# A change to a kernel

A Trainium2 kernel in raw Bass. Each change is traced through the code before it is run; then its result is given, and at the end why.

## The inputs

The reference program's inputs, by name, type and shape:

~~~text
x: float32 [8, 256, 128]
ctx_1024: float32 [8, 1601, 128]
mask_BxS2_bf0: bool [8, 1601]
g_xattn: float32 [1]
g_ffn: float32 [1]
L0_xattn_Wq: float32 [128, 1024]
L0_xattn_bq: float32 [1024]
L0_xattn_Wk: float32 [128, 1024]
L0_xattn_bk: float32 [1024]
L0_xattn_Wv: float32 [128, 1024]
L0_xattn_bv: float32 [1024]
L0_xattn_Wo: float32 [1024, 128]
L0_xattn_bo: float32 [128]
L0_ffn_W1: float32 [8, 128, 512]
L0_ffn_b1: float32 [8, 512]
L0_ffn_W2: float32 [8, 512, 128]
L0_ffn_b2: float32 [8, 128]
L0_ffn_Wr: float32 [128, 8]
L0_ffn_br: float32 [8]
~~~

## The kernel

This version passes the check below. Parts that the changes do not touch are left out, as marked.

~~~python
import concourse.bass as bass
from concourse import mybir
from contextlib import ExitStack
fp32 = mybir.dt.float32
bf16 = mybir.dt.bfloat16
i32 = mybir.dt.int32
u8 = mybir.dt.uint8
ALU = mybir.AluOpType
ACT = mybir.ActivationFunctionType
AX = mybir.AxisListType
P = 128
B, S, D = 8, 256, 128
SK = 1601
H, DK = 16, 64
E, F = 8, 512
QT = S // P
NT = B * QT
PAIRS = H // 2
FC = F // P
# ... lines 20 to 24 left out
SCALE = DK ** -0.5
# ... lines 26 to 28 left out
RS_MAGIC = float(0x5F3759DF)
# ... lines 30 to 36 stand in the diff
RING = 8
EARLY = ((B - 1) * S - E * (P - 1) + P - 1) // P
# ... lines 39 to 45 stand in the diff
        self.engine, self.sem, self.base, self.n = engine, sem, 0, 0
# ... lines 47 to 49 left out
    def wait(self):
        self.engine.wait_ge(self.sem, self.base + self.n)
    def enter(self, turn, each):
# ... lines 53 to 58 left out
def wait(engine, sem, value):
    if not isinstance(value, int) or value > 0:
        engine.wait_ge(sem, value)
def flamingo_layer(nc, x, ctx_in, mask, g_attn, g_ffn, wq, bq, wk, bk, wv, bv, wo, bo, w1, b1, w2, b2, wr, br, out):
    ctx = ExitStack()
    with ctx:
        def sb(name, shape, dt=fp32):
            return ctx.enter_context(nc.sbuf_tensor(name, shape, dt))
        def pb(name):
            return ctx.enter_context(nc.psum_tensor(name, [P, 512], fp32))
# ... lines 69 to 76 stand in the diff
        xT, cT = in_T[:, 0:S], in_T[:, S:2 * S]
        q_T = sb("q_T", [P, PAIRS, S])
        k_T = sb("k_T", [P, PAIRS, S])
        v_nat = sb("v_nat", [P, QT, H * DK])
# ... lines 81 to 94 left out
        blind_col = sb("blind_col", [P, B, QT])
# ... lines 96 to 104 stand in the diff
        packs = sb("packs", [P, E, PACK])
        w1_s = packs[:, :, 0:F]
        w2_s = packs[:, :, W2_AT:PACK].rearrange("p e (c d) -> p e c d", c=FC)
        wr_s = sb("wr_s", [P, E])
        NB = 3 * PAIRS + E * FC
# ... lines 110 to 121 left out
        ident = sb("ident", [P, P])
        before = sb("before", [P, P], bf16)
# ... lines 124 to 156 left out
        next_row = sb("next_row", [P, E])
        region = sb("region", [P, E])
        pad_rows = sb("pad_rows", [P, PADS, ROW])
# ... lines 160 to 173 left out
        tile_expert = sb("tile_expert", [1, NTILES], i32)
        tile_row = sb("tile_row", [1, NTILES], i32)
        pad_at = sb("pad_at", [1, E], i32)
# ... lines 177 to 180 left out
        rest_all = sb("rest_all", [P, E, D])
# ... lines 182 to 190 stand in the diff
        ps_o = pb("ps_o")
# ... lines 192 to 200 left out
        ps_x = ps_s
        ps_h = ps_t
# ... lines 203 to 209 left out
        ld_bias, ld_small, ld_mask, ld_ffn = sem("ld_bias"), sem("ld_small"), sem("ld_mask"), sem("ld_ffn")
# ... lines 211 to 219 left out
        q_done, kv_done = sem("q_done"), sem("kv_done")
# ... lines 221 to 227 left out
        residual_ready = sem("residual_ready")
# ... lines 229 to 239 left out
                                                         sem("rest_ready"))
# ... lines 241 to 247 stand in the diff
        w1_ready, w2_ready, h_done, h_kept = sem("w1_ready"), sem("w2_ready"), sem("h_done"), sem("h_kept")
        y2_done, based, out_ready = sem("y2_done"), sem("based"), sem("out_ready")
        out_stored = [sem(f"out_stored{r}") for r in range(RING)]
        block = ctx.enter_context(nc.Block())
        @block.sync
        def _(sp):
# ... lines 254 to 259 left out
            sp.dma_start(wk_s[:, :], wk).then_inc(ld_wk, 16)
# ... lines 261 to 264 left out
            sp.dma_start(wv_s[:, :], wv).then_inc(ld_wv, 16)
            sp.dma_start(wq_s[:, :], wq).then_inc(ld_wq, 16)
# ... lines 267 to 273 left out
            sp.dma_start(x_nat[:, QT:NT, :], x[1:B].rearrange("b (t p) d -> p (b t) d", p=P)).then_inc(ld_x[1], 16)
# ... lines 275 to 281 left out
            sp.dma_start(w1_s, w1.rearrange("e d f -> d e f")).then_inc(ld_ffn, 16)
            for e in range(E):
                sp.dma_start(w2_s[:, e], w2[e].rearrange("(c p) d -> p c d", p=P)).then_inc(ld_ffn, 16)
            sp.dma_start(b2_s[:, :], b2).then_inc(ld_ffn, 16)
            with sp.Fori(1, B) as b:
                sp.wait_ge(ctx_sum_ready, b)
                sp.dma_start(ctx_buf[:, 0:FULL], ctx_in[bass.ds(b, 1), 0:FULL * P, :].rearrange(
                    "o (p j) d -> p (o j) d", p=P)).then_inc(ld_ctx, 16)
                sp.dma_start(ctx_buf[0:TAIL, FULL:FULL + 1], ctx_in[bass.ds(b, 1), FULL * P:SK, :].rearrange(
                    "o p d -> p o d")).then_inc(ld_ctx, 16)
# ... lines 292 to 298 stand in the diff
            sp.wait_ge(early_table_ready, 1)
# ... lines 300 to 305 stand in the diff
            for k in range(EARLY, RING):
                at = sp.value_load(tile_row[0:1, k:k + 1], min_val=0, max_val=PADROW)
                if k == EARLY:
                    sp.wait_ge(scattered, 16 * NT)
                sp.dma_start(tile_in[:, k], sorted_rows[bass.ds(at, P), :]).then_inc(tile_loaded[k], 16)
            with sp.Fori(1, NTILES // RING) as i:
                for r in range(RING):
                    at = sp.value_load(tile_row[0:1, bass.ds(i * RING + r, 1)], min_val=0, max_val=PADROW)
                    sp.wait_ge(out_stored[r], i * 16)
                    sp.dma_start(tile_in[:, r], sorted_rows[bass.ds(at, P), :]).then_inc(tile_loaded[r], 16)
        @block.gpsimd
        def _(pool):
# ... lines 318 to 339 left out
            g.iota(token_ids[:, :], pattern=[[P, NT]], base=0, channel_multiplier=1).then_inc(const_ready, 1)
# ... lines 341 to 343 left out
            g.memset(pad_rows[:, :, 2 * D:ROW].bitcast(i32), NOBODY).then_inc(const_ready, 1)
# ... lines 345 to 365 left out
            def sum_context(b):
                pool.wait_ge(ld_ctx, 32 * b + 32)
                g.tensor_tensor(ctx_buf[:, 0:6, :], ctx_buf[:, 0:6, :], ctx_buf[:, 6:12, :], ALU.add
                                ).then_inc(half_summed, 1)
                pool.wait_ge(half_summed, b + 1)
                g.tensor_tensor(ctx_buf[:, 9:12, :], ctx_buf[:, 0:3, :], ctx_buf[:, 3:6, :], ALU.add
                                ).then_inc(csum_ready, 1)
            def residual_of(b):
# ... lines 374 to 383 left out
                g.tensor_tensor(residual[:, :, :], residual[:, :, :], blind_y[:, :, :], ALU.add
                                ).then_inc(residual_ready, 1)
            def scatter(b):
                pool.wait_ge(slots_ready, b + 1)
                settle(pool)
                for t in range(QT):
                    g.indirect_dma_start(out=sorted_rows[:, :],
                                         out_offset=bass.IndirectOffsetOnAxis(ap=slot_i[:, t:t + 1], axis=0),
                                         in_=rows[:, t, :], in_offset=None).then_inc(scattered, 16)
            def batch(b, first=False, last=False):
                for j in range(PAIRS):
# ... lines 395 to 408 stand in the diff
            for j in range(SUMS):
# ... lines 410 to 413 left out
            batch(0, first=True)
# ... lines 415 to 426 stand in the diff
                settle(pool)
                g.indirect_dma_start(
                    out=out_rows, out_offset=bass.IndirectOffsetOnAxis(
# ... lines 430 to 437 stand in the diff
            with pool.Fori(0, TURNS) as i:
                for r in range(RING):
                    store(i * RING + EARLY + r, (EARLY + r) % RING)
            for r in range(RING):
                pool.wait_ge(out_stored[r], 16 * (TURNS + (r < EARLY)))
        @block.scalar
        def _(act):
# ... lines 445 to 450 left out
            def keep_inT(b):
                act.wait_ge(inT_done, b + 1)
                s.activation(in_T[:, :], ps_q[:, :], ACT.Copy).then_inc(inT_ready, 1)
            def keep_q(p, j, bank=ps_q):
                act.wait_ge(q_done, p + 1)
                s.activation(q_T[:, j, :], bank[:, 0:S], ACT.Identity,
                             bias=bias_T[:, j:j + 1]).then_inc(q_act, 1)
            def keep_kv(p, j, bank=ps_kv):
                act.wait_ge(kv_done, p + 1)
                s.activation(k_T[:, j, :], bank[:, 0:S], ACT.Identity,
                             bias=bias_T[:, PAIRS + j:PAIRS + j + 1]).then_inc(k_kept, 1)
                s.activation(v_nat[:, :, j * P:(j + 1) * P],
                             bank[:, S:2 * S].rearrange("p (t n) -> p t n", t=QT), ACT.Copy).then_inc(v_kept, 1)
            def keep_oT(b, p, j):
                act.wait_ge(pv_done, p + 1)
                wait(act, wo_done, b)
                s.activation(o_T[:, j, :], ps_o[:, 0:S], ACT.Identity,
                             bias=bias_T[:, 2 * PAIRS + j:2 * PAIRS + j + 1]).then_inc(oT_kept, 1)
            def exponential(p, h, slot):
# ... lines 470 to 472 left out
                for t, (lo, hi) in enumerate(((0, P), (P, W3))):
                    s.activation(prob[:, slot, lo:hi], masked[:, slot % 2, lo:hi], ACT.Exp,
                                 bias=neg_max[:, slot, t:t + 1], scale=-1.0,
                                 accum_out=row_sum[:, slot, t:t + 1]).then_inc(exp_done, 1)
            def keep_wvT(half):
                act.wait_ge(wvT_done, half + 1)
                s.activation(wv_T[:, half * (PAIRS // 2):(half + 1) * (PAIRS // 2), :],
                             ps_w[:, :].rearrange("p (c n) -> p c n", n=P), ACT.Copy).then_inc(wvT_kept, 1)
            def keep_wvo():
                act.wait_ge(wvo_done, 1)
                s.activation(wvo[:, :], ps_wvo, ACT.Copy).then_inc(wvo_kept, 1)
                s.activation(blind_col[:, :, :], ps_blind.rearrange("p (t b) -> p b t", t=QT), ACT.Copy
                             ).then_inc(blind_kept, 1)
            def keep_mean(b):
                act.wait_ge(mean_done, b + 1)
                s.activation(ctx_mean[:, :], ps_mean, ACT.Copy).then_inc(mean_kept, 1)
            def keep_y(b):
                act.wait_ge(y_done, b + 1)
                wait(act, residual_ready, b)
                s.activation(tg_mean[:, :], ps_y, ACT.Identity, scale=tg[:, 0:1]).then_inc(y_kept, 1)
            def keep_x2T(b):
                act.wait_ge(x2T_done, b + 1)
                s.activation(x2_T[:, :], ps_w[:, S:2 * S], ACT.Copy).then_inc(x2T_kept, 1)
            def batch(b, first=False, last=False):
# ... lines 497 to 503 stand in the diff
                            exponential(8 * b + j + AHEAD, h, (2 * (j + AHEAD) + h) % SLOTS)
# ... lines 505 to 509 left out
                    if first and 2 <= j < 4:
# ... lines 511 to 528 stand in the diff
                             ps_all[half][:, :].rearrange("p (e d) -> p e d", d=D), ACT.Copy).then_inc(rest_kept, 1)
            act.wait_ge(first_cT_done, 1)
            s.activation(cT, ps_s[0][:, 0:S], ACT.Copy).then_inc(first_cT_ready, 1)
            act.wait_ge(biasT_done, 1)
            s.activation(bias_T[:, :], ps_w[:, 0:NB], ACT.Copy).then_inc(biasT_ready, 1)
            act.wait_ge(biasT_ready, 1)
            for j in range(PAIRS):
                if j == X_AT:
                    act.wait_ge(inT_done, 1)
                    s.activation(xT, ps_s[1][:, 0:S], ACT.Copy).then_inc(inT_ready, 1)
# ... lines 539 to 548 left out
            with act.Fori(1, B - 1) as b:
                batch(b)
            batch(B - 1, last=True)
            def keep_tileT(tile, r):
                act.wait_ge(tileT_done, tile + 1)
                s.activation(tile_T[:, r % 2, :], ps_x[r % 2][:, 0:P], ACT.Copy).then_inc(tileT_kept, 1)
            def keep_hidden(tile, r):
# ... lines 556 to 579 stand in the diff
                    keep_x2T(B - 1)
            keep_tileT(EARLY, EARLY % RING)
            with act.Fori(0, TURNS) as i:
                for r in range(RING):
                    tile = i * RING + EARLY + r
                    keep_tileT(tile + 1, (EARLY + r + 1) % RING)
                    act.wait_ge(w1_ready, i * RING + r + 1)
                    keep_hidden(tile, (EARLY + r) % RING)
        @block.vector
        def _(dve):
# ... lines 590 to 619 left out
            def normalise_x(b):
                wait(dve, inT_done, b)
                for t in range(QT):
                    i = b * QT + t
                    v.tensor_scalar(x_norm[:, t, :], x_nat[:, bass.ds(i, 1), :], rstd[:, bass.ds(i, 1)],
                                    nmr[:, bass.ds(i, 1)], ALU.mult, ALU.add).then_inc(xnorm_ready, 1)
# ... lines 626 to 655 left out
            def second_norm(b, step, bank=ps_w):
                a, y, t_ = rs_a[:, 0:QT], rs_y[:, 0:QT], rs_t[:, 0:QT]
                if step == 0:
                    dve.wait_ge(wo_done, b + 1)
                    dve.wait_ge(residual_ready, b + 1)
                    wait(dve, scattered, 16 * QT * b)
                    for t in range(QT):
                        v.scalar_tensor_tensor(out=rows[:, t, 0:D], in0=bank[:, t * D:(t + 1) * D],
                                               scalar=tg[:, 0:1], in1=residual[:, t, :], op0=ALU.mult, op1=ALU.add
                                               ).then_inc(x2_ready, 1)
                    n.up(v.tensor_copy(rows[:, :, 2 * D].bitcast(i32), token_ids[:, bass.ds(b * QT, QT)]))
                elif step == 1:
                    dve.wait_ge(x2_ready, 2 * (b + 1))
                    for t in range(QT):
                        n.up(v.bn_stats(stats2[:, t, :], rows[:, t, 0:D]))
                elif step == 2:
                    n.wait()
                    settle(dve)
                    for t in range(QT):
                        n.up(v.bn_aggr(mv2[:, t, :], stats2[:, t, :]))
                elif step == 3:
                    n.wait()
                    n.up(v.tensor_scalar(a, mv2[:, :, 1], EPS, None, ALU.add))
                elif step < 14:
                    inverse_root_step(step - 4, a, y, t_, rstd2[:, :])
                elif step == 14:
                    n.wait()
                    n.up(v.scalar_tensor_tensor(out=nmr2[:, :], in0=mv2[:, :, 0], scalar=-1.0, in1=rstd2[:, :],
                                                op0=ALU.mult, op1=ALU.mult))
                elif step == 15:
                    n.wait()
                    for t in range(QT):
                        v.tensor_scalar(rows[:, t, D:2 * D], rows[:, t, 0:D], rstd2[:, t:t + 1], nmr2[:, t:t + 1],
                                        ALU.mult, ALU.add).then_inc(rows_ready, 1)
            def choose(b, step):
                number = e_less[:, None, :].to_broadcast([P, QT, E])
                if step == 0:
                    dve.wait_ge(logits_done, b + 1)
                    n.up(v.tensor_tensor(logits[:, :, :], ps_lg, br_all[:, None, :].to_broadcast([P, QT, E]), ALU.add))
                elif step == 1:
                    n.wait()
                    n.up(v.reduce_max(best[:, :], logits[:, :, :], AX.X))
                elif step == 2:
                    n.wait()
                    n.up(v.tensor_tensor(hit[:, :, :], logits[:, :, :], best[:, :, None].to_broadcast([P, QT, E]),
                                         ALU.is_equal))
                elif step == 3:
                    n.wait()
                    n.up(v.tensor_tensor(hit[:, :, :], hit[:, :, :], number, ALU.mult))
                elif step == 4:
                    n.wait()
                    n.up(v.tensor_reduce(pick[:, :], hit[:, :, :], AX.X, ALU.min))
                elif step == 5:
                    n.wait()
                    mine = pick[:, :, None].to_broadcast([P, QT, E])
                    v.tensor_tensor(choice_b[:, :, :], number, mine, ALU.is_equal).then_inc(choice_ready, 1)
                    n.up(v.tensor_tensor(choice[:, :, :], number, mine, ALU.is_equal))
            def place(b, step):
                if step == 0:
                    dve.wait_ge(rank_done, b + 1)
                    n.wait()
                    n.up(v.tensor_tensor(rank[:, :, :], ps_rk, next_row[:, None, :].to_broadcast([P, QT, E]), ALU.add))
                elif step == 1:
                    n.wait()
                    n.up(v.tensor_tensor(rank[:, :, :], rank[:, :, :], choice[:, :, :], ALU.mult))
                    n.up(v.tensor_tensor(next_row[:, :], next_row[:, :], ps_ct, ALU.add))
                elif step == 2:
                    n.wait()
                    n.up(v.reduce_sum(slot_f[:, :], rank[:, :, :], AX.X))
                elif step == 3:
                    n.wait()
                    v.tensor_copy(slot_i[:, :], slot_f[:, :]).then_inc(slots_ready, 1)
            def sum_context(b):
                dve.wait_ge(csum_ready, b + 1)
                wait(dve, mean_done, b)
                v.reduce_sum(ctx_sum[:, :], ctx_buf[:, 9:13, :].rearrange("p j d -> p d j"), AX.X
                             ).then_inc(ctx_sum_ready, 1)
            def bias_columns(step):
                b1_T = bias_T[:, 3 * PAIRS:NB].rearrange("p (e c) -> p e c", e=E)
                if step == 0:
                    n.up(v.tensor_scalar(relu_b1[:, :, :], b1_T, 0.0, None, ALU.max))
                    v.tensor_copy(packs[:, :, B1_AT:W2_AT], b1_T).then_inc(b1_ready, 1)
                else:
                    n.wait()
                    v.tensor_tensor(relu_col[:, :, :, :], relu_b1[:, :, :, None].to_broadcast([P, E, FC, E]),
                                    eye[:, :, None, :].to_broadcast([P, E, FC, E]), ALU.mult).then_inc(col_ready, 1)
# ... lines 742 to 758 left out
            def expert_and_jump(k0, k1):
                n.up(v.reduce_sum(tab_f[:, 1, k0:k1], jumped[:, 0:k1 - k0, :], AX.X))
                n.up(v.tensor_scalar(tile_expert[:, k0:k1], tab_f[:, 0, k0:k1], float(E - 1), None, ALU.min))
            def first_rows(k0, k1):
                n.up(v.scalar_tensor_tensor(out=tab_f[:, 1, k0:k1], in0=tile_f[:, 0:k1 - k0], scalar=float(P),
                                            in1=tab_f[:, 1, k0:k1], op0=ALU.mult, op1=ALU.add))
# ... lines 765 to 771 stand in the diff
                    n.up(v.tensor_scalar(jump[:, :], tiles_e[:, :], -float(P), float(CAP), ALU.mult, ALU.add))
                elif step == 2:
                    passed_by(0, EARLY)
                    n.up(v.tensor_tensor(before_e[:, :], tiles_e[:, :], tiles_to[:, :], ALU.subtract))
                elif step == 3:
                    jumps_of(0, EARLY)
                    n.up(v.tensor_scalar(before_e[:, :], before_e[:, :], float(EARLY), None, ALU.add))
                elif step == 4:
                    expert_and_jump(0, EARLY)
                    n.up(v.scalar_tensor_tensor(out=early_e[:, 0:E], in0=before_e[:, :], scalar=0.0,
                                                in1=tiles_e[:, :], op0=ALU.max, op1=ALU.min))
                elif step == 5:
                    first_rows(0, EARLY)
                    n.up(v.tensor_tensor(jump_late[:, :], early_e[:, 1:E + 1], early_e[:, 0:E], ALU.subtract))
                    n.up(v.tensor_scalar(start_late[:, :], early_e[:, 0:1], float(P), None, ALU.mult))
                elif step == 6:
                    n.up(v.tensor_scalar(tile_row[:, 0:EARLY], tab_f[:, 1, 0:EARLY], float(PADROW), None, ALU.min))
                    n.up(v.tensor_scalar(jump_late[:, :], jump_late[:, :], float(P), float(CAP), ALU.mult, ALU.add))
                elif step == 7:
                    v.engine_nop().then_inc(early_table_ready, 1)
            def late_table(step):
# ... lines 793 to 809 left out
                elif step == 7:
                    n.up(v.tensor_scalar(tile_row[:, EARLY:NTILES], tab_f[:, 1, EARLY:NTILES], start_late[0:1, 0:1],
# ... lines 812 to 817 stand in the diff
                    if here < 3 * (B - 2):
                        if here % 3 == 1:
                            norm_stats(2 + here // 3)
                        if here % 3 == 2:
                            norm_sums(2 + here // 3)
                    if 20 <= here < 32:
                        norm_scales(2 * QT, NT, here - 20)
                    if 40 <= here < 42:
                        bias_columns(here - 40)
                    if here == 19:
                        sum_context(0)
# ... lines 829 to 851 stand in the diff
                    ahead = not (last and j >= PAIRS - AHEAD)
# ... lines 853 to 916 left out
            with dve.Fori(1, B - 1) as b:
                n.enter(b - 1, PER_BATCH)
                batch(b)
                n.leave(B - 2)
# ... lines 921 to 933 stand in the diff
                                       ).then_inc(based, 1)
            def finish(tile, r):
                dve.wait_ge(y2_done, tile + 1)
# ... lines 937 to 984 stand in the diff
                    expert = expert_of(tile + 1)
# ... lines 986 to 992 stand in the diff
        def _(pe):
            t_ = nc.tensor
            def mm(out_, lhsT, rhs, start=True, stop=True, loose=False):
                return t_.matmul(out_, lhsT, rhs, start=start, stop=stop, skip_group_check=loose)
# ... lines 997 to 1011 left out
            def project_q(b, j):
# ... lines 1013 to 1018 left out
                mm(ps_q[:, 0:S], wq_s[:, j * P:(j + 1) * P], xT).then_inc(q_done, 1)
            def keys_and_values(j, bank, first=False):
# ... lines 1021 to 1026 left out
                last.then_inc(kv_done, 1)
# ... lines 1028 to 1079 left out
            def norm_transposes(b, upto):
                pe.wait_ge(rows_ready, 2 * b + 2)
                wait(pe, y_kept, upto)
                for t in range(QT):
                    last = t_.transpose(ps_w[:, S + t * P:S + (t + 1) * P], rows[:, t, D:2 * D], ident[:, :])
                last.then_inc(x2T_done, 1)
            def router(b):
                pe.wait_ge(x2T_kept, b + 1)
                for t in range(QT):
                    last = mm(ps_lg[:, t, :], x2_T[:, t * P:(t + 1) * P], wr_s[:, :])
                last.then_inc(logits_done, 1)
            def ranks(b):
                pe.wait_ge(choice_ready, b + 1)
                mm(ps_rk[:, 0, :], before[:, :], choice_b[:, 0, :])
                mm(ps_rk[:, 1, :], before[:, :], choice_b[:, 1, :], stop=False)
                mm(ps_rk[:, 1, :], ones_b[:, :], choice_b[:, 0, :], start=False)
                mm(ps_ct, ones_b[:, :], choice_b[:, 0, :], stop=False)
                mm(ps_ct, ones_b[:, :], choice_b[:, 1, :], start=False).then_inc(rank_done, 1)
# ... lines 1098 to 1112 left out
            def mean_of(b):
                pe.wait_ge(ctx_sum_ready, b + 1)
                wait(pe, x2_ready, 2 * b)
                mm(ps_mean, ctx_sum[:, :], mean_w[:, :]).then_inc(mean_done, 1)
            def mean_through_wvo(b):
                pe.wait_ge(mean_kept, b + 1)
                mm(ps_y, ctx_mean[:, :], wvo[:, :]).then_inc(y_done, 1)
# ... lines 1120 to 1130 left out
            def rest_product():
                pe.wait_ge(empty_kept, 1)
                mm(ps_rest, others_p[0:E, :], empty[:, :]).then_inc(rest_done, 1)
# ... lines 1134 to 1140 left out
            def empty_product(e):
                if e == 0:
                    pe.wait_ge(b1_ready, 1)
                    pe.wait_ge(col_ready, 1)
                    pe.wait_ge(ld_ffn, 16 * (E + 2))
                    pe.wait_ge(v_kept, 8 * B)
                for c in range(FC):
                    last = mm(ps_c, relu_col[:, e, c, :], w2_s[:, e, c, :], start=e + c == 0,
# ... lines 1149 to 1154 stand in the diff
                    if not (last and j >= PAIRS - AHEAD):
# ... lines 1156 to 1162 left out
                    if first and 2 <= j < 4:
# ... lines 1164 to 1179 stand in the diff
                            rest_product()
                        if j == REST_AT + 1:
                            rest_everywhere()
                    values(p, j)
                    if last and j > 0:
# ... lines 1185 to 1195 stand in the diff
                    output_projection(b)
# ... lines 1197 to 1207 left out
            t_.transpose(ps_w[:, 0:NB], bias_rows[:, :], ident[0:NB, 0:NB]).then_inc(biasT_done, 1)
# ... lines 1209 to 1227 left out
            batch(0, first=True)
            pe.wait_ge(ld_small, 16 * 5)
# ... lines 1230 to 1239 stand in the diff
                    pe.wait_ge(w1_early, tile + 1)
                else:
# ... lines 1242 to 1248 stand in the diff
                wait(pe, out_ready, tile - 1)
                for c in range(FC):
                    pe.wait_ge(h_kept, FC * tile + c + 1)
# ... lines 1252 to 1260 stand in the diff
                    norm_transposes(B - 1, B)
                first_product(tile, tile, True)
                if tile == LN_AT:
                    router(B - 1)
# ... lines 1265 to 1289 stand in the diff
        'L0_xattn_Wv', 'L0_xattn_bv', 'L0_xattn_Wo', 'L0_xattn_bo', 'L0_ffn_W1', 'L0_ffn_b1', 'L0_ffn_W2', 'L0_ffn_b2',
# ... lines 1291 to 1305 left out
~~~

## The check

Each version is built for the chip and then run in the instruction-level simulator with its race detector on. The run must end, and the outputs must be finite and agree with the reference within bounds. A version can fail by a data race, a semaphore race, a deadlock, NaN or inf, wrong values, a read of memory that it has not written, or a refusal by the build. The simulator fills memory that was never written with NaN and refuses most reads of bytes that still belong to an earlier tile. The race detector takes semaphore waits and drains, with what follows from them, as order. Queue order serves between TensorE's matmuls and transposes, except in the row-tile case below; on another engine it does not order a compute instruction's write after an earlier compute instruction's read, whatever the distance. It also counts as data races, when nothing orders them, two engines on one PSUM bank and 32-partition quadrant, reads included; two matmuls from different row tiles of one tiling mode into one bank and quadrant; and two Pool instructions in which different Q7 cores both read or both write the same 16 partitions, the cores being counted from each operand's start partition. A wait on an engine's compute instruction covers its earlier compute instructions. Most reads of SBUF or PSUM bytes last written under another tensor's name are refused, padding included.

## Change 1, to the kernel above

~~~diff
--- before.py
+++ after.py
@@ -30,7 +30,7 @@
 TAIL = SK - (SK // P) * P
 FULL = SK // P
 CAP = B * S + (QT + 1) * P
-PADS = QT + 1
+PADS = 2 * QT + 1
 PADROW = E * CAP
 ROW = 2 * D + 1
 MT = (B * S + E * (P - 1)) // P
@@ -39,7 +39,6 @@
 TURNS = (MT - EARLY) // RING
 NTILES = MT + 1
 assert (MT - EARLY) % RING == 0 and NTILES % RING == 0
-SP_PADS = 2
 NOBODY = 1 << 20
 class Count:
     def __init__(self, engine, sem):
@@ -69,8 +68,10 @@
         def sem(name):
             return ctx.enter_context(nc.semaphore(name))
         sorted_rows = nc.dram_tensor("sorted_rows", (PADROW + P, ROW), fp32, kind="Internal").ap()
-        x_nat = sb("x_nat", [P, NT, D])
-        ctx_nat = sb("ctx_nat", [P, NT, D])
+        W1R = RING
+        nat = sb("nat", [P, W1R * (F + FC)])
+        ctx_nat = nat[:, 0:NT * D].rearrange("p (t d) -> p t d", d=D)
+        x_nat = nat[:, NT * D:2 * NT * D].rearrange("p (t d) -> p t d", d=D)
         x_norm = sb("x_norm", [P, QT, D])
         ctx_now = sb("ctx_now", [P, QT, D])
         in_T = sb("in_T", [P, 2 * S])
@@ -96,9 +97,9 @@
         blind_y = sb("blind_y", [P, QT, D])
         wv_T = sb("wv_T", [P, PAIRS, P])
         wvo = sb("wvo", [P, D])
-        wq_s = sb("wq_s", [P, H * DK])
-        wk_s = sb("wk_s", [P, H * DK])
-        wv_s = sb("wv_s", [P, H * DK])
+        W2R = RING
+        w_in = sb("w_in", [P, W2R * FC * D])
+        wq_s, wk_s, wv_s = (w_in[:, i * H * DK:(i + 1) * H * DK] for i in range(3))
         wo_s = sb("wo_s", [P, PAIRS, D])
         B1_AT, W2_AT = F, F + FC
         PACK = W2_AT + FC * D
@@ -182,9 +183,8 @@
         tile_in = sb("tile_in", [P, RING, ROW])
         tile_out = sb("tile_out", [P, RING, D])
         tile_T = sb("tile_T", [P, 2, P])
-        w1_now = sb("w1_now", [P, 2, W2_AT])
-        W2R = 4
-        w2_now = sb("w2_now", [P, W2R, PACK - W2_AT])
+        w1_now = nat[:, :].rearrange("p (r n) -> p r n", r=W1R)
+        w2_now = w_in[:, :].rearrange("p (r n) -> p r n", r=W2R)
         hidden = sb("hidden", [P, 2, F])
         ps_s = [pb("ps_s0"), pb("ps_s1")]
         ps_t = [pb("ps_t0"), pb("ps_t1")]
@@ -241,7 +241,7 @@
         rest_spread, rest_kept = sem("rest_spread"), sem("rest_kept")
         pad_ready = sem("pad_ready")
         early_table_ready, table_ready = sem("early_table_ready"), sem("table_ready")
-        padded, pool_padded = sem("padded"), sem("pool_padded")
+        padded = sem("padded")
         tile_loaded = [sem(f"tile_loaded{r}") for r in range(RING)]
         tileT_done, tileT_kept = sem("tileT_done"), sem("tileT_kept")
         w1_early = sem("w1_early")
@@ -292,7 +292,7 @@
             sp.wait_ge(const_ready, CONSTS)
             sp.dma_start(sorted_rows[PADROW:PADROW + P, :], pad_rows[:, 0, :]).then_inc(padded, 16)
             sp.wait_ge(pad_ready, 1)
-            for e in range(SP_PADS):
+            for e in range(E):
                 at = sp.value_load(pad_at[0:1, e:e + 1], min_val=0, max_val=PADROW - PADS * P)
                 sp.dma_start(sorted_rows[bass.ds(at, PADS * P), :].rearrange("(p t) n -> p t n", p=P),
                              pad_rows[:, :, :]).then_inc(padded, 16)
@@ -300,6 +300,7 @@
             for k in range(EARLY):
                 at = sp.value_load(tile_row[0:1, k:k + 1], min_val=0, max_val=PADROW)
                 if k == 0:
+                    sp.wait_ge(padded, 16 * (E + 1))
                     sp.wait_ge(scattered, 16 * (NT - QT))
                 sp.dma_start(tile_in[:, k], sorted_rows[bass.ds(at, P), :]).then_inc(tile_loaded[k], 16)
             sp.wait_ge(table_ready, 1)
@@ -395,14 +396,16 @@
                     if not (last and j >= PAIRS - SUMS):
                         for h in range(2):
                             normalise(8 * b + j + SUMS, h, (2 * (j + SUMS) + h) % SLOTS)
-                    if j == (7 if first else 4):
+                    if j == (7 if first else 3 if last else 4):
                         if first:
                             pool.wait_ge(tgbo_ready, 1)
                             pool.wait_ge(blind_kept, 1)
                         residual_of(b)
                     if j == 3 and not last:
                         sum_context(b + 1)
-                    if j == 7 and not first:
+                    if j == (4 if last else 7) and not first:
+                        if last:
+                            pool.wait_ge(padded, 16 * (E + 1))
                         scatter(b - 1)
                     if first and j == 0:
                         sum_context(0)
@@ -415,12 +418,6 @@
             with pool.Fori(1, B - 1) as b:
                 batch(b)
             batch(B - 1, last=True)
-            pool.wait_ge(pad_ready, 1)
-            pool.wait_ge(tile_loaded[0], 16)
-            for e in range(SP_PADS, E):
-                at = pool.value_load(pad_at[0:1, e:e + 1], min_val=0, max_val=PADROW - PADS * P)
-                pool.dma_start(sorted_rows[bass.ds(at, PADS * P), :].rearrange("(p t) n -> p t n", p=P),
-                               pad_rows[:, :, :]).then_inc(pool_padded, 16)
             out_rows = out.rearrange("b s d -> (b s) d")
             def store(tile, r):
                 pool.wait_ge(out_ready, tile + 1)
@@ -430,8 +427,6 @@
                         ap=tile_in[:, r, 2 * D:ROW].bitcast(i32), axis=0),
                     in_=tile_out[:, r, :], in_offset=None, bounds_check=B * S - 1, oob_is_err=False
                 ).then_inc(out_stored[r], 16)
-            pool.wait_ge(padded, 16 * (SP_PADS + 1))
-            pool.wait_ge(pool_padded, 16 * (E - SP_PADS))
             scatter(B - 1)
             for tile in range(EARLY):
                 store(tile, tile)
@@ -497,7 +492,7 @@
                 for j in range(PAIRS):
                     if j == 0 and not last:
                         context_now(b + 1)
-                    if j == 4 and not first:
+                    if j == 4 and not first and not last:
                         keep_x2T(b - 1)
                     if not (last and j >= PAIRS - AHEAD):
                         for h in range(2):
@@ -511,18 +506,34 @@
                         keep_wvT(j - 2)
                     if first and j == 4:
                         keep_wvo()
-                    if j == (5 if first else 1):
+                    if j == (5 if first else 0 if last else 1):
                         keep_mean(b)
-                    if j == (6 if first else 2):
+                    if j == (6 if first else 1 if last else 2):
                         keep_y(b)
+                    if last and j == 2:
+                        keep_x2T(b - 1)
                     keep_oT(b, 8 * b + j, j)
+                    if last and j == 5:
+                        act.wait_ge(early_table_ready, 1)
+                        act.wait_ge(ld_ffn, 16 * (E + 2))
+                        for tile in range(3):
+                            early_w1(tile)
                     if last and j == REST_AT + 1:
                         keep_rest(0)
                         keep_rest(1)
+                        for tile in range(3, 5):
+                            early_w1(tile)
                     if j == 0 and not last:
                         keep_inT(b + 1)
                 if not last:
                     keep_kv(8 * (b + 1) + 7, 7)
+            def expert_of(tile):
+                return act.value_load(tile_expert[0:1, tile:tile + 1], min_val=0, max_val=E - 1)
+            def early_w1(tile):
+                expert = expert_of(tile)
+                act.wait_ge(residual_ready, B)
+                s.activation(w1_now[:, tile, :], packs[:, bass.ds(expert, 1), 0:W2_AT], ACT.Copy
+                             ).then_inc(w1_early, 1)
             def keep_rest(half):
                 act.wait_ge(rest_spread, half + 1)
                 s.activation(rest_all[:, half * (E // 2):(half + 1) * (E // 2), :],
@@ -556,24 +567,14 @@
                 act.wait_ge(h_done, tile + 1)
                 for c in range(FC):
                     s.activation(hidden[:, r % 2, c * P:(c + 1) * P], ps_h[r % 2][:, c * P:(c + 1) * P], ACT.Relu,
-                                 bias=w1_now[:, r % 2, B1_AT + c:B1_AT + c + 1]).then_inc(h_kept, 1)
-            def expert_of(tile):
-                return act.value_load(tile_expert[0:1, tile:tile + 1], min_val=0, max_val=E - 1)
-            def early_w1(tile, expert):
-                wait(act, h_kept, FC * (tile - 1))
-                s.activation(w1_now[:, tile % 2, :], packs[:, bass.ds(expert, 1), 0:W2_AT], ACT.Copy
-                             ).then_inc(w1_early, 1)
-            act.wait_ge(early_table_ready, 1)
-            act.wait_ge(ld_ffn, 16 * (E + 2))
-            early_w1(0, expert_of(0))
-            expert = expert_of(1)
+                                 bias=w1_now[:, r % W1R, B1_AT + c:B1_AT + c + 1]).then_inc(h_kept, 1)
             keep_tileT(0, 0)
+            early_w1(5)
             for tile in range(EARLY):
                 if tile < EARLY - 1:
                     keep_tileT(tile + 1, tile + 1)
-                    early_w1(tile + 1, expert)
-                if tile < EARLY - 2:
-                    expert = expert_of(tile + 2)
+                if tile == 1:
+                    early_w1(6)
                 act.wait_ge(w1_early, tile + 1)
                 keep_hidden(tile, tile)
                 if tile == LN_AT - 1:
@@ -765,7 +766,6 @@
             def early_table(step):
                 n.wait()
                 if step == 0:
-                    v.tensor_copy(pad_at[:, :], next_row[0:1, :]).then_inc(pad_ready, 1)
                     tiles_so_far(1 - P)
                 elif step == 1:
                     n.up(v.tensor_tensor_scan(tiles_to[:, :], ones_r[0:1, 0:E], tiles_e[:, :], 0.0, ALU.mult, ALU.add))
@@ -812,6 +812,16 @@
                                          float(PADROW), ALU.add, ALU.min))
                 elif step == 8:
                     v.engine_nop().then_inc(table_ready, 1)
+            def expert_of(tile):
+                return dve.value_load(tile_expert[0:1, bass.ds(tile, 1)], min_val=0, max_val=E - 1)
+            def early_w2(tile):
+                if tile == 0:
+                    dve.wait_ge(early_table_ready, 1)
+                    dve.wait_ge(ld_ffn, 16 * (E + 2))
+                    dve.wait_ge(q_done, 8 * B)
+                    dve.wait_ge(kv_done, 8 * B)
+                expert = expert_of(tile)
+                v.tensor_copy(w2_now[:, tile, :], packs[:, bass.ds(expert, 1), W2_AT:PACK]).then_inc(w2_ready, 1)
             def between(b, j, at, first, last):
                 here = 6 * j + at
                 if first:
@@ -829,23 +839,35 @@
                     if here == 36:
                         sum_context(b + 1)
                     return
-                if here == 36 and not last:
-                    sum_context(b + 1)
-                if 4 <= here < 20:
-                    second_norm(b - 1, here - 4)
-                if 30 <= here < 36:
-                    choose(b - 1, here - 30)
-                if 38 <= here < 42:
-                    place(b - 1, here - 38)
-                if last and here == 36:
+                if not last:
+                    if here == 36:
+                        sum_context(b + 1)
+                    if 4 <= here < 20:
+                        second_norm(b - 1, here - 4)
+                    if 30 <= here < 36:
+                        choose(b - 1, here - 30)
+                    if 38 <= here < 42:
+                        place(b - 1, here - 38)
+                    return
+                if here == 0:
+                    n.wait()
+                    v.tensor_copy(pad_at[:, :], next_row[0:1, :]).then_inc(pad_ready, 1)
+                for step in LAST_NORM.get(here, ()):
+                    second_norm(b - 1, step)
+                for step in LAST_CHOOSE.get(here, ()):
+                    choose(b - 1, step)
+                for step in LAST_PLACE.get(here, ()):
+                    place(b - 1, step)
+                for step in LAST_TABLE.get(here, ()):
+                    early_table(step)
+                if here == 6 * REST_AT - 1:
                     dve.wait_ge(empty_done, 1)
                     v.tensor_tensor(empty[:, :], ps_c, b2_s[:, :], ALU.add).then_inc(empty_kept, 1)
-                if last and here == 41:
+                if here == 6 * REST_AT + 5:
                     dve.wait_ge(rest_done, 1)
                     v.tensor_tensor(rest[:, :], ps_rest, b2_s[:, :], ALU.add).then_inc(rest_ready, 1)
-                if last and here >= 42:
-                    for step in ((0,), (1,), (2,), (3,), (4, 5), (6, 7))[here - 42]:
-                        early_table(step)
+                if 38 <= here < 38 + EARLY:
+                    early_w2(here - 38)
             def batch(b, first=False, last=False):
                 for j in range(PAIRS):
                     p = 8 * b + j
@@ -921,13 +943,13 @@
             batch(B - 1, last=True)
             def weights_of(tile, r, part):
                 if part == 0:
-                    dve.wait_ge(h_kept, FC * (tile - 1))
-                    v.tensor_copy(w1_now[:, r % 2, :], packs[:, bass.ds(expert, 1), 0:W2_AT]).then_inc(w1_ready, 1)
+                    wait(dve, h_kept, FC * (tile - W1R + 1))
+                    v.tensor_copy(w1_now[:, r % W1R, :], packs[:, bass.ds(expert, 1), 0:W2_AT]).then_inc(w1_ready, 1)
                 else:
                     wait(dve, y2_done, tile - W2R + 1)
                     v.tensor_copy(w2_now[:, r % W2R, :], packs[:, bass.ds(expert, 1), W2_AT:PACK]
                                   ).then_inc(w2_ready, 1)
-            def rest_to(tile, r, turn):
+            def rest_to(tile, r, turn, expert):
                 dve.wait_ge(tile_loaded[r], 16 * turn + 16)
                 v.scalar_tensor_tensor(out=tile_in[:, r, 0:D], in0=rest_all[:, bass.ds(expert, 1), :],
                                        scalar=tg[:, 1:2], in1=tile_in[:, r, 0:D], op0=ALU.mult, op1=ALU.add
@@ -937,48 +959,34 @@
                 dve.wait_ge(based, tile + 1)
                 v.scalar_tensor_tensor(out=tile_out[:, r, :], in0=ps_out[r % 2][:, 0:D], scalar=tg[:, 1:2],
                                        in1=tile_in[:, r, 0:D], op0=ALU.mult, op1=ALU.add).then_inc(out_ready, 1)
-            def expert_of(tile):
-                return dve.value_load(tile_expert[0:1, bass.ds(tile, 1)], min_val=0, max_val=E - 1)
             dve.wait_ge(ld_ffn, 16 * (E + 2))
             for step in range(16):
                 second_norm(B - 1, step, ps_q)
-            expert = expert_of(0)
-            weights_of(0, 0, 1)
-            expert = expert_of(1)
-            weights_of(1, 1, 1)
+            def early_rest(tile):
+                rest_to(tile, tile, 0, expert_of(tile))
+            dve.wait_ge(rest_kept, 2)
+            for tile in range(3):
+                early_rest(tile)
+            finish(0, 0)
             for step in range(6):
                 choose(B - 1, step)
-            dve.wait_ge(rest_kept, 2)
-            for tile in range(2):
-                expert = expert_of(tile)
-                rest_to(tile, tile, 0)
-            for tile in range(2, W2R):
-                expert = expert_of(tile)
-                weights_of(tile, tile, 1)
-                rest_to(tile, tile, 0)
-            expert = expert_of(W2R)
-            finish(0, 0)
-            weights_of(W2R, W2R, 1)
-            rest_to(W2R, W2R, 0)
+            finish(1, 1)
+            early_rest(3)
             for step in range(4):
                 place(B - 1, step)
+            finish(2, 2)
+            early_rest(4)
             for step in range(9):
-                if step == 3:
-                    finish(1, 1)
+                if step == 4:
+                    finish(3, 3)
                 late_table(step)
-            expert = expert_of(W2R + 1)
-            weights_of(W2R + 1, W2R + 1, 1)
-            finish(2, 2)
-            rest_to(W2R + 1, W2R + 1, 0)
-            expert = expert_of(W2R + 2)
-            weights_of(W2R + 2, W2R + 2, 1)
-            finish(3, 3)
-            rest_to(W2R + 2, W2R + 2, 0)
+            early_rest(5)
             expert = expert_of(EARLY)
             weights_of(EARLY, EARLY, 0)
+            weights_of(EARLY, EARLY, 1)
+            early_rest(6)
             finish(4, 4)
-            weights_of(EARLY, EARLY, 1)
-            rest_to(EARLY, EARLY, 0)
+            rest_to(EARLY, EARLY, 0, expert)
             with dve.Fori(0, TURNS) as i:
                 for r in range(RING):
                     tile = i * RING + EARLY + r
@@ -986,7 +994,7 @@
                     weights_of(tile + 1, EARLY + r + 1, 0)
                     finish(tile - 2, (EARLY + r - 2) % RING)
                     weights_of(tile + 1, EARLY + r + 1, 1)
-                    rest_to(tile + 1, (EARLY + r + 1) % RING, i + (EARLY + r + 1) // RING)
+                    rest_to(tile + 1, (EARLY + r + 1) % RING, i + (EARLY + r + 1) // RING, expert)
             for tile in range(MT - 2, MT):
                 finish(tile, tile % RING)
         @block.tensor
@@ -1149,6 +1157,10 @@
                               stop=e + c == E + FC - 2)
                 if e == E - 1:
                     last.then_inc(empty_done, 1)
+            def tile_transpose(tile, r):
+                pe.wait_ge(tile_loaded[r], 16 * (tile // RING) + 16)
+                wait(pe, tileT_kept, tile - 1)
+                t_.transpose(ps_x[r % 2][:, 0:P], tile_in[:, r, D:2 * D], ident[:, :]).then_inc(tileT_done, 1)
             def batch(b, first=False, last=False):
                 for j in range(PAIRS):
                     p = 8 * b + j
@@ -1164,16 +1176,22 @@
                         wv_transposes(j - 2)
                     if first and j == 4:
                         wv_through_wo()
-                    if j == (5 if first else 1):
+                    if j == (5 if first else 0 if last else 1):
                         if first:
                             pe.wait_ge(wvo_kept, 1)
                             pe.wait_ge(blind_kept, 1)
                         mean_of(b)
-                    if j == (6 if first else 2):
+                    if j == (6 if first else 1 if last else 2):
                         mean_through_wvo(b)
-                    if j == 6 and not first:
+                    if j == 6 and not first and not last:
                         ranks(b - 1)
                     if last:
+                        if j == 2:
+                            norm_transposes(b - 1, b + 1)
+                        if j == 3:
+                            router(b - 1)
+                        if j == 4:
+                            ranks(b - 1)
                         for e in EMPTY_AT.get(j, ()):
                             empty_product(e)
                         if j == REST_AT:
@@ -1185,11 +1203,12 @@
                         last_projection(j - 1)
                     if j == 0 and not last:
                         input_transposes(b + 1)
-                    if j == 3 and not first:
+                    if j == 3 and not first and not last:
                         norm_transposes(b - 1, b + 1)
-                    if j == 4 and not first:
+                    if j == 4 and not first and not last:
                         router(b - 1)
                 if last:
+                    tile_transpose(0, 0)
                     last_projection(PAIRS - 1)
                 elif first:
                     project_kv(b + 1, 7)
@@ -1230,10 +1249,6 @@
             with pe.Fori(1, B - 1) as b:
                 batch(b)
             batch(B - 1, last=True)
-            def tile_transpose(tile, r, turn):
-                pe.wait_ge(tile_loaded[r], 16 * turn + 16)
-                wait(pe, tileT_kept, tile - 1)
-                t_.transpose(ps_x[r % 2][:, 0:P], tile_in[:, r, D:2 * D], ident[:, :]).then_inc(tileT_done, 1)
             def first_product(tile, r, early=False):
                 pe.wait_ge(tileT_kept, tile + 1)
                 if early:
@@ -1242,7 +1257,7 @@
                     pe.wait_ge(w1_ready, tile + 1 - EARLY)
                 wait(pe, h_kept, FC * (tile - 1))
                 for c in range(FC):
-                    last = mm(ps_h[r % 2][:, c * P:(c + 1) * P], w1_now[:, r % 2, c * P:(c + 1) * P],
+                    last = mm(ps_h[r % 2][:, c * P:(c + 1) * P], w1_now[:, r % W1R, c * P:(c + 1) * P],
                               tile_T[:, r % 2, :])
                 last.then_inc(h_done, 1)
             def second_product(tile, r):
@@ -1252,9 +1267,8 @@
                     last = mm(ps_out[r % 2][:, 0:D], hidden[:, r % 2, c * P:(c + 1) * P],
                               w2_now[:, r % W2R, c * D:(c + 1) * D], start=c == 0, stop=c == FC - 1)
                 last.then_inc(y2_done, 1)
-            tile_transpose(0, 0, 0)
             first_product(0, 0, True)
-            tile_transpose(1, 1, 0)
+            tile_transpose(1, 1)
             for tile in range(1, EARLY):
                 if tile == LN_AT:
                     pe.wait_ge(rest_kept, 2)
@@ -1265,25 +1279,30 @@
                 if tile == LN_AT + 1:
                     ranks(B - 1)
                 if tile < EARLY - 1:
-                    tile_transpose(tile + 1, tile + 1, 0)
+                    tile_transpose(tile + 1, tile + 1)
                 pe.wait_ge(w2_ready, tile)
                 second_product(tile - 1, tile - 1)
-            tile_transpose(EARLY, EARLY % RING, EARLY // RING)
-            with pe.Fori(0, TURNS) as i:
-                for r in range(RING):
-                    tile = i * RING + EARLY + r
-                    first_product(tile, (EARLY + r) % RING)
-                    tile_transpose(tile + 1, (EARLY + r + 1) % RING, i + (EARLY + r + 1) // RING)
+            pe.wait_ge(w2_ready, EARLY)
+            second_product(EARLY - 1, EARLY - 1)
+            tile_transpose(EARLY, EARLY % RING)
+            for tile in range(EARLY, MT):
+                first_product(tile, tile % RING)
+                tile_transpose(tile + 1, (tile + 1) % RING)
+                if tile > EARLY:
                     pe.wait_ge(w2_ready, tile)
-                    second_product(tile - 1, (EARLY + r - 1) % RING)
+                    second_product(tile - 1, (tile - 1) % RING)
             pe.wait_ge(w2_ready, MT)
             second_product(MT - 1, (MT - 1) % RING)
 def Q_ON_ACT(j):
     return j % 2 == 0
-EMPTY_AT = {0: (0, 1), 1: (2, 3), 2: (4,), 3: (5,), 4: (6,), 5: (7,)}
-REST_AT = 6
+EMPTY_AT = {0: (0, 1), 1: (2, 3), 2: (4,), 3: (5,), 4: (6, 7)}
+REST_AT = 5
+LAST_NORM = {0: (0,), 1: (1,), 2: (2, 3), 3: (4, 5), 4: (6, 7), 5: (8, 9), 6: (10, 11), 7: (12, 13), 8: (14,), 9: (15,)}
+LAST_CHOOSE = {21: (0, 1), 22: (2, 3), 23: (4, 5)}
+LAST_PLACE = {27: (0, 1), 28: (2, 3)}
+LAST_TABLE = {29: (0, 1), 30: (2, 3), 31: (4, 5), 32: (6, 7)}
 X_AT = 3
-LN_AT = 1
+LN_AT = 3
 CONSTS = 17
 PER_BATCH = 37
 _INS = ['x', 'ctx_1024', 'mask_BxS2_bf0', 'g_xattn', 'g_ffn', 'L0_xattn_Wq', 'L0_xattn_bq', 'L0_xattn_Wk', 'L0_xattn_bk',
~~~

### Trace

1. Hunks in order.
- PADS 3 to 5, so `pad_rows` and each expert's pad DMA grow; SP_PADS goes.
- `nat` [P, 8*516] holds `ctx_nat`, `x_nat` and later `w1_now`. `w_in` [P, 4096] holds wq, wk, wv and later `w2_now`, 8 slots each.
- `pool_padded` goes. SP pads all experts and waits `padded` before the first tile load.
- Pool: last batch has residual at j=3, scatter(B-2) at j=4 behind `padded`; its own pads go.
- ACT: last batch shifts keep_mean, keep_y, keep_x2T and adds `early_w1` for tiles 0 to 6.
- DVE: `pad_at` at here 0, LAST_* schedule, `early_w2` at here 38 to 44, new tail order, `rest_to` takes `expert`.
- PE: mean, norm transposes, router and ranks move in the last batch; tile_transpose(0,0) precedes the last projection; the tile loop is unrolled; LN_AT 1 to 3, REST_AT 6 to 5.

2. Constants. EARLY = (1792-1016+127)//128 = 7, MT = 3064//128 = 23, TURNS = 2, NTILES = 24. Space: nat is +128 bytes over the two old tensors, w1_now -4128, w_in +4096, w2_now -8192, pad_rows +2056. The sum is -6040 bytes, so nothing overflows.

3. Views. NT*D = 2048, twice is 4096 <= 4128. Each w1 slot is 516 = W2_AT. w_in needs 3072 for the weights and 8*512 = 4096 for the ring. Each pair of uses shares one tensor name.

4. Padding range. At here 0 of batch 7, `next_row` has passed place(0..5). Do 640 rows suffice? Two batches remain: 512 rows plus at most 127 to fill a tile, 639. The region offset is at most 1536+640 = 2176, under CAP 2432. The highest `at` is 7*2432+1536 = 18560, under PADROW-640 = 18816. Scatter(B-3) may still be in flight, but it writes rows below `next_row`. Scatter(B-2) follows `pool.wait_ge(padded, 16 * (E + 1))`: 1+8 DMAs give 144, the full count.

5. `pad_at` copy. It reads `next_row` after `n.wait()`, which covers the last `n.up` on that tensor. The next write of `next_row`, at here 27, follows many n.wait on later DVE instructions, each covering the copy. `pad_at` is written once.

6. Last-batch chain, searched for a cycle. DVE here 0 waits `wo_done` 7, from PE's batch 6 tail. PE j=0 mean_of waits `x2_ready` 14 from here 0; ACT j=0 keeps it; PE j=1 gives y; ACT j=1 keep_y. DVE step 15 at here 9 gives rows_ready 14; PE transposes at j=2, ACT keeps at j=2 before keep_oT. Router at PE j=3, choose at here 21 to 23, ranks at PE j=4, place at 27 and 28. Each consumer sits at or after its producer. Part of DVE's batch body is left out, so its waits before here 0 cannot be read.

7. Pool j=4 blocks on `slots_ready` 7, at here 28. Its own normalise for j+SUMS precedes this wait in the same trip, and SP's pads need only `pad_ready` at here 0 and earlier context sums. Residual at j=3 needs y from ACT j=1. No cycle appears.

8. Rest path. Empties 6 and 7 at PE j=4, `empty_done` read at here 29, rest_product at PE j=5, `rest_done` at here 35, rest_everywhere at j=6, keep_rest at ACT j=6. `rest_ready` is incremented after place's reads, so it still covers those PSUM reads. The old relative order is kept.

9. Do the early_w1 writes overtake readers of x_nat? Slot 3 spans 1548 to 2063 and slot 4 starts at 2064, in x_nat. `act.wait_ge(residual_ready, B)` covers Pool's last residual and its earlier reads. DVE's normalise_x and the context copies for batch 7 lie behind the transposes ACT already waited for through `inT_done`. The b1 columns of packs were written by DVE before `early_table_ready`. DVE slot 7 follows second_norm(B-1, 0), which waits `residual_ready` 8.

10. early_w2 over wq/wk/wv. `dve.wait_ge(q_done, 8 * B)` and `kv_done` at 64 cover all projections; wv_transposes were earlier PE work. Tile 0's waits serve the later six. Tile experts 0 to 6 are complete through `early_table_ready`.

11. Ring reuse. weights_of(7): h_kept 0 and y2_done 0, both skipped, slots unused as weights. Tile 8 waits h_kept 4 and y2_done 1, so slot 0 is finished by ACT's bias reads and PE. Tile 23 waits h_kept 64 and y2_done 16, tile 15 done, same slot 7. Indices (EARLY+r+1)%8 and tile%8 agree.

12. Counts. w1_early reaches 7 (3+2+1+1). w2_ready reaches 7 from early_w2, then one per tile. PE waits 7 for second_product(6); tile 7's trip skips its second product, tile 8 waits 8, the tail waits 23. Every product runs once. `hidden` has no y2_done wait, but first_product(t) still follows second_product(t-2) on PE, and h_done covers it.

13. Tail by hand. PE: second(0), second(1), then at tile 3 norm_transposes and router; second(2) waits out_ready 1 = finish(0). DVE finishes 0 before choose. Ranks at tile 4; second(3) waits finish(1), which follows choose and precedes place. second(4) waits finish(2), second(5) finish(3) in late_table, second(6) finish(4), which needs only y2_done 5. ACT keeps x2T after hidden 2, matching LN_AT-1. rest_to(7) needs scatter(7), whose slots come from place. Tile 8 waits tile_loaded[0] at 32, after store(0). No cycle.

14. Tile 0 moved before last_projection(7): tile_loaded[0] needs scatter(B-2), pads and the early table, none of them dependent on that projection. ps_s[0] was read before the probabilities that values(7) consumed.

15. PSUM in the early tiles. Formerly w2_ready for tile 0 came after second_norm(B-1) had read ps_q; now it comes before. If ps_out held ps_q, second_product(0) or (1) could meet that read. The definition of ps_out is left out, so no fault can be drawn from it. For the banks of rest_everywhere, second(0) waits h_kept, after keep_rest on ACT, which covers them. For ps_o, the last projection's wait on oT precedes.

16. Names: `expert_of` and `early_w1` on ACT are defined before batch(0) is called; LAST_* are module globals bound before the kernel runs. `weights_of` uses `expert`, assigned at tile 7 and in the loop.

17. Weighing. No printed line gives a fault. The riskiest new access is ACT's early write over x_nat, closed by `act.wait_ge(residual_ready, B)`; the residual doubt is the unseen ps_out bank of step 15. A pass is expected.

Verdict before the run: it passes the check (chance of passing: 75 in 100).

### Result

The version passed the check. It also gave the right result on a Trainium2 chip.

## Why change 1 passed

A near version deadlocked:

~~~text
DeadlockException: Deadlock detected!
simulate(): machine quiescent with 22 timeline(s) still parked — deadlock:
  Core 0: PE waits for ACT, ACT waits for PE.
  The program has branches, so an instruction said to be still to come may never run.
  Core 0: PE is stuck at I-4989 (Matmult, kernel.py:1002): h_kept (Sem195) is 24 and must be >= 25. ACT I-1656 (Activation, kernel.py:569) would add 1, but comes 2 instructions after I-1653, where ACT is stuck; 35 more instructions would add to it.
[cut]
~~~

From that version to this one:

~~~diff
--- before.py
+++ after.py
@@ -572,5 +572,6 @@
             early_w1(5)
             for tile in range(EARLY):
-                keep_tileT(tile + 1, (tile + 1) % RING)
+                if tile < EARLY - 1:
+                    keep_tileT(tile + 1, tile + 1)
                 if tile == 1:
                     early_w1(6)
@@ -579,4 +580,5 @@
                 if tile == LN_AT - 1:
                     keep_x2T(B - 1)
+            keep_tileT(EARLY, EARLY % RING)
             with act.Fori(0, TURNS) as i:
                 for r in range(RING):
~~~

The easiest place to break was the hand-over from the early tiles to the loop. PE now issues `second_product(EARLY - 1, EARLY - 1)` before `tile_transpose(EARLY, EARLY % RING)`. Its first wait on `h_kept`, `pe.wait_ge(h_kept, FC * tile + c + 1)` with tile 6 and c 0, asks for 25. Transpose 7, which raises `tileT_done` to 8, is queued behind it.

In this version ACT skips the copy at tile 6 through `if tile < EARLY - 1:`. It runs `keep_hidden(6, 6)`, which takes `h_kept` from 24 to 28, and only then `keep_tileT(EARLY, EARLY % RING)`, which waits for `tileT_done` 8. PE can therefore finish product 6 and issue the transpose.

The near version ran `keep_tileT(tile + 1, (tile + 1) % RING)` at tile 6 as well, ahead of `keep_hidden`. The message shows PE with `h_kept` at 24 and 25 required, and the incrementing I-1656 two instructions after I-1653, where ACT is stuck. That I-1653 is the copy of tile 7 waiting for `tileT_done` 8 is likely: the message does not print its wait. The rule, from the code and the message, is that a queue blocked at its head never reaches a later increment.

The trace in hindsight. The forecast was right. Step 13 decided it, but it walked PE against DVE and closed "No cycle" without placing ACT's copy of tile 7 against hidden 6, the pair on which the near version hung.
Step 13, "needs only y2_done 5": false, `finish(4, 4)` also waits for `based` 5, given by `early_rest(4)`.
Step 7, "need only `pad_ready` at here 0 and earlier context sums": false, `sp.wait_ge(const_ready, CONSTS)` stands before the pads too.
Step 1, "last batch ... adds `early_w1` for tiles 0 to 6": false, the last batch holds tiles 0 to 4, and `early_w1(5)` and `early_w1(6)` come after it.
None of these changes the outcome. Steps 6 and 15 rested on left-out lines; the pass shows that the simulator found no fault at the banks `ps_out` names, though not which banks they are, and the correct chip run gives no sign of a fault there.

To carry over. When a change moves a product ahead of the next tile's transpose on PE, place the copy and the activation of those same two tiles on ACT's queue in order, and check that the activation the product waits for is not behind the copy that waits for the transpose.
